# Attention phase: VectorE's layer-norm moments, expert choice and placement moved earlier in each head's step, with a new head timetable

A Trainium2 kernel in raw Bass, reviewed for correctness before it was run.

## The reference

~~~python
import numpy as np
import jax
import jax.numpy as jnp
def _softmax(x, axis=-1):
    return jax.nn.softmax(x, axis=axis)
def _gelu(x):
    return jax.nn.gelu(x, approximate=True)
def _silu(x):
    return jax.nn.silu(x)
def _sigmoid(x):
    return jax.nn.sigmoid(x)
def _layernorm(x, axis=-1, eps=1e-05):
    m = jnp.mean(x, axis=axis, keepdims=True)
    v = jnp.var(x, axis=axis, keepdims=True)
    return (x - m) / jnp.sqrt(v + eps)
def _scatter_add(tgt, idx, src, axis=0):
    return tgt.at[idx].add(src)
def _segment_sum(src, seg, n):
    return jax.ops.segment_sum(src, seg, n)
kernel_name = 'mk_macaron_d1_jaxref_r8_475aeb'
def setup_inputs(seed: int=0):
    np.random.seed(seed)
    _w = jnp.asarray
    def _L0_attn_setup():
        import jax, jax.numpy as jnp
        import numpy as np
        B, S, D = (2, 256, 256)
        H, DH, GROUPS = (16, 128, 4)
        KV = H // GROUPS
        G = GROUPS
        key = jax.random.key(seed)
        ks = jax.random.split(key, 5)
        sd = 1.0 / np.sqrt(D)
        return {'x': jax.random.normal(ks[0], (B, S, D), dtype=jnp.float32), 'Wq': jax.random.normal(ks[1], (D, H * DH), dtype=jnp.float32) * sd, 'bq': jnp.zeros((H * DH,), dtype=jnp.float32), 'Wk': jax.random.normal(ks[2], (D, KV * DH), dtype=jnp.float32) * sd, 'bk': jnp.zeros((KV * DH,), dtype=jnp.float32), 'Wv': jax.random.normal(ks[3], (D, KV * DH), dtype=jnp.float32) * sd, 'bv': jnp.zeros((KV * DH,), dtype=jnp.float32), 'Wo': jax.random.normal(ks[4], (H * DH, D), dtype=jnp.float32) * (1.0 / np.sqrt(H * DH)), 'bo': jnp.zeros((D,), dtype=jnp.float32)}
    _L0_attn_in = _L0_attn_setup()
    def _L0_ffn_setup():
        import jax, jax.numpy as jnp
        import numpy as np
        B, T, D = (2, 128, 256)
        E, K, H = (64, 4, 64)
        S, HS = (2, H * K)
        CAP = 64
        key = jax.random.key(seed)
        ks = jax.random.split(key, 9)
        scale = 0.02
        return {'x': jax.random.normal(ks[0], (B, T, D), jnp.float32), 'Wr': jax.random.normal(ks[1], (D, E), jnp.float32) * scale, 'router_bias': jnp.zeros((E,), jnp.float32), 'Wg': jax.random.normal(ks[2], (E, D, H), jnp.float32) * scale, 'Wu': jax.random.normal(ks[3], (E, D, H), jnp.float32) * scale, 'Wd': jax.random.normal(ks[4], (E, H, D), jnp.float32) * scale, 'Sg': jax.random.normal(ks[5], (S, D, HS), jnp.float32) * scale, 'Su': jax.random.normal(ks[6], (S, D, HS), jnp.float32) * scale, 'Sd': jax.random.normal(ks[7], (S, HS, D), jnp.float32) * scale}
    _L0_ffn_in = _L0_ffn_setup()
    _d = {'L0_attn_x': _L0_attn_in['x'], 'L0_attn_Wq': _L0_attn_in['Wq'], 'L0_attn_bq': _L0_attn_in['bq'], 'L0_attn_Wk': _L0_attn_in['Wk'], 'L0_attn_bk': _L0_attn_in['bk'], 'L0_attn_Wv': _L0_attn_in['Wv'], 'L0_attn_bv': _L0_attn_in['bv'], 'L0_attn_Wo': _L0_attn_in['Wo'], 'L0_attn_bo': _L0_attn_in['bo'], 'L0_ffn_Wr': _L0_ffn_in['Wr'], 'L0_ffn_router_bias': _L0_ffn_in['router_bias'], 'L0_ffn_Wg': _L0_ffn_in['Wg'], 'L0_ffn_Wu': _L0_ffn_in['Wu'], 'L0_ffn_Wd': _L0_ffn_in['Wd'], 'L0_ffn_Sg': _L0_ffn_in['Sg'], 'L0_ffn_Su': _L0_ffn_in['Su'], 'L0_ffn_Sd': _L0_ffn_in['Sd']}
    _x0 = _d['L0_attn_x']
    _d['L0_attn_x'] = jax.random.normal(jax.random.fold_in(jax.random.key(seed), 1), (8, 256, 256), dtype=_x0.dtype)
    del _x0
    return _d
def reference(L0_attn_x, L0_attn_Wq, L0_attn_bq, L0_attn_Wk, L0_attn_bk, L0_attn_Wv, L0_attn_bv, L0_attn_Wo, L0_attn_bo, L0_ffn_Wr, L0_ffn_router_bias, L0_ffn_Wg, L0_ffn_Wu, L0_ffn_Wd, L0_ffn_Sg, L0_ffn_Su, L0_ffn_Sd):
    def _L0_attn_ref(x, Wq, bq, Wk, bk, Wv, bv, Wo, bo):
        import jax, jax.numpy as jnp
        import numpy as np
        B, S, D = (2, 256, 256)
        H, DH, GROUPS = (16, 128, 4)
        KV = H // GROUPS
        G = GROUPS
        b, s, _ = x.shape
        Q = (x @ Wq + bq).reshape(b, s, KV, G, DH)
        K = (x @ Wk + bk).reshape(b, s, KV, DH)
        V = (x @ Wv + bv).reshape(b, s, KV, DH)
        scale = 1.0 / np.sqrt(DH).astype(np.float32)
        scores = jnp.einsum('bqkgd,bpkd->bkgqp', Q, K) * scale
        attn = jax.nn.softmax(scores, axis=-1)
        out = jnp.einsum('bkgqp,bpkd->bqkgd', attn, V)
        out = out.reshape(b, s, H * DH)
        return out @ Wo + bo
    def _L0_ffn_ref(x, Wr, router_bias, Wg, Wu, Wd, Sg, Su, Sd):
        import jax, jax.numpy as jnp
        import numpy as np
        B, T, D = (2, 128, 256)
        E, K, H = (64, 4, 64)
        S, HS = (2, H * K)
        CAP = 64
        Bx, Tx, Dx = x.shape
        N = Bx * Tx
        flat = x.reshape(N, Dx)
        logits = flat @ Wr + router_bias
        scores = jax.nn.softmax(logits, axis=-1)
        topk_scores, topk_idx = jax.lax.top_k(scores, K)
        topk_scores = topk_scores / topk_scores.sum(-1, keepdims=True)
        eid = topk_idx.reshape(-1)
        w = topk_scores.reshape(-1)
        tok = jnp.repeat(jnp.arange(N), K)
        oh = jax.nn.one_hot(eid, E, dtype=jnp.int32)
        pos = (jnp.cumsum(oh, axis=0) * oh).sum(-1) - 1
        valid = pos < CAP
        xb = jnp.zeros((E, CAP, Dx), x.dtype).at[eid, pos].set(flat[tok], mode='drop')
        h = jax.nn.silu(jnp.einsum('ecd,edh->ech', xb, Wg)) * jnp.einsum('ecd,edh->ech', xb, Wu)
        yb = jnp.einsum('ech,ehd->ecd', h, Wd)
        y = yb[eid, jnp.minimum(pos, CAP - 1)] * (w * valid)[:, None]
        out = jnp.zeros((N, Dx), x.dtype).at[tok].add(y)
        hs = jax.nn.silu(jnp.einsum('nd,sdh->nsh', flat, Sg)) * jnp.einsum('nd,sdh->nsh', flat, Su)
        out = out + jnp.einsum('nsh,shd->nd', hs, Sd)
        return out.reshape(Bx, Tx, Dx)
    x = L0_attn_x
    x = x + 0.5 * _L0_ffn_ref(_layernorm(x, axis=-1), L0_ffn_Wr, L0_ffn_router_bias, L0_ffn_Wg, L0_ffn_Wu, L0_ffn_Wd, L0_ffn_Sg, L0_ffn_Su, L0_ffn_Sd)
    x = x + _L0_attn_ref(_layernorm(x, axis=-1), L0_attn_Wq, L0_attn_bq, L0_attn_Wk, L0_attn_bk, L0_attn_Wv, L0_attn_bv, L0_attn_Wo, L0_attn_bo)
    x = x + 0.5 * _L0_ffn_ref(_layernorm(x, axis=-1), L0_ffn_Wr, L0_ffn_router_bias, L0_ffn_Wg, L0_ffn_Wu, L0_ffn_Wd, L0_ffn_Sg, L0_ffn_Su, L0_ffn_Sd)
    return x
_drawn_inputs = setup_inputs
def setup_inputs(seed=0):
    import zlib
    import numpy as np
    out = dict(_drawn_inputs(seed))
    spreads = {'L0_attn_bq': (0.0, 0.733),
     'L0_attn_bk': (0.0, 0.8),
     'L0_attn_bv': (0.0, 0.1),
     'L0_attn_bo': (0.0, 0.1),
     'L0_ffn_router_bias': (0.0, 0.8)}
    factors = {'L0_ffn_Wr': 8.0, 'L0_ffn_Wg': 8.0, 'L0_ffn_Wu': 8.0, 'L0_ffn_Wd': 8.0}
    for name, (base, spread) in spreads.items():
        noise = np.random.default_rng([zlib.crc32(name.encode()), seed]).standard_normal(out[name].shape)
        drawn = base * np.exp(spread * noise) if base else spread * noise
        out[name] = jnp.asarray(drawn.astype(out[name].dtype))
    for name, factor in factors.items():
        out[name] = (out[name] * factor).astype(out[name].dtype)
    return out
~~~

## The kernel before

This version passed the check below.

Parts that the change does not touch are left out, as marked.

~~~python
from contextlib import ExitStack
import concourse.bass as bass
from concourse import mybir
F32 = mybir.dt.float32
F32R = mybir.dt.float32r
BF16 = mybir.dt.bfloat16
U32 = mybir.dt.uint32
ALU = mybir.AluOpType
ACT = mybir.ActivationFunctionType
AX = mybir.AxisListType
P = 128
D = 256
C = D // P
NB = 8
S = 256
J = S // P
H, DH, KV = 16, 128, 4
GROUP = H // KV
E, K, HID, CAP = 64, 4, 64, 64
HS = 512
HC = HS // P
SCALE = float(DH) ** -0.5
EPS = 1e-5
DROPPED = 8192
SLOTS = E * CAP
ROWS = NB * S * K
NOWHERE = 2 * ROWS
TAG = 8 * SLOTS
WIDE = D + 2 * K
CREDIT = 2
DMA = 16
def at(n):
    return n + CREDIT
def settle(engine, passed):
    engine.sem_inc(passed, 1)
def split_product(pe, out, left, right, start, stop):
# ... lines 37 to 39 left out
class Memory:
    def __init__(self, nc, ctx, kept, phase, part=None):
        self.nc, self.ctx, self.kept, self.phase, self.part = nc, ctx, kept, phase, part or phase
    def sb(self, name, shape, dt=F32):
        return self.ctx.enter_context(self.nc.sbuf_tensor(f"{self.phase}_{name}", shape, dt))
    def ps(self, name, shape, dt=F32):
        return self.ctx.enter_context(self.nc.psum_tensor(f"{self.phase}_ps_{name}", shape, dt))
    def sem(self, name):
        name = f"{self.part}_{name}"
        if name not in self.kept:
            self.kept[name] = self.nc.alloc_semaphore(name)
# ... lines 51 to 53 left out
def setup_phase(nc, W, a):
    with ExitStack() as ctx:
# ... lines 56 to 64 left out
        with nc.Block() as block:
# ... lines 66 to 101 left out
            def _(dve):
# ... lines 103 to 107 left out
                dve.wait_ge(cols_done, 1)
                dve.tensor_scalar(W["bias"][:, 0:H], bias_cols[:, 0:H], SCALE, None, ALU.mult)
                dve.tensor_copy(W["bias"][:, H:25], bias_cols[:, H:25])
                dve.wait_ge(hi_done, 2)
# ... lines 112 to 127 left out
                act.activation(W["up"][0][:, :, :], raw_up[:, :, :], ACT.Copy).then_inc(hi_done, 1)
            @block.tensor
            def _(pe):
                pe.wait_ge(made, 1)
                pe.wait_ge(b_in, 4 * DMA)
                pe.transpose(bias_cols[:, 0:25], bias_rows[:, :], W["ident"][0:25, 0:25]).then_inc(cols_done, 1)
class Columns:
    def __init__(self, m, W, norm, xn, xt, bank, norm_made=False):
        self.norm_made = norm_made
        self.W, self.norm, self.xn, self.xt, self.bank = W, norm, xn, xt, bank
        self.stats = m.sb("stats", [P, J, 6])
        self.moments = m.sb("moments", [P, J, 2])
        self.variance = m.sb("variance", [P, J])
        self.minus_mean = m.sb("minus_mean", [P, J])
        self.scale_shift = m.sb("scale_shift", [P, 2, J])
        self.var_ready, self.scale_ready, self.rows_ready, self.hi_ready, self.psum, self.ready = m.sems(
            "var_ready scale_ready rows_ready hi_ready columns_psum columns_ready")
    def dve_credits(self, dve):
        dve.sem_inc(self.var_ready, CREDIT)
        dve.sem_inc(self.ready, CREDIT)
    def pool_credits(self, pool):
        pool.sem_inc(self.scale_ready, CREDIT)
    def act_credits(self, act):
        act.sem_inc(self.rows_ready, CREDIT)
        act.sem_inc(self.hi_ready, CREDIT)
    def pe_credits(self, pe):
        pe.sem_inc(self.psum, CREDIT)
    def dve_moments(self, dve, b):
        dve.wait_ge(self.scale_ready, at(b))
        settle(dve, self.W["passed_dve"])
        for j in range(J):
            dve.bn_stats(self.stats[:, j, :], self.W["x"][:, b, j, :])
        dve.drain()
        for j in range(J):
            dve.bn_aggr(self.moments[:, j, :], self.stats[:, j, :])
        dve.drain()
        dve.tensor_scalar(self.minus_mean[:, :], self.moments[:, :, 0], -1.0, None, ALU.mult)
        dve.tensor_scalar(self.variance[:, :], self.moments[:, :, 1], EPS, None, ALU.add).then_inc(self.var_ready, 1)
    def pool_scale(self, pool, b):
        pool.wait_ge(self.var_ready, at(b + 1))
        pool.tensor_tensor(self.scale_shift[:, 0, :], self.variance[:, :], self.W["half"][:, :], ALU.pow)
        pool.drain()
        pool.tensor_tensor(self.scale_shift[:, 1, :], self.minus_mean[:, :], self.scale_shift[:, 0, :], ALU.mult)
        pool.drain()
        pool.tensor_copy(self.norm[:, b, :, :], self.scale_shift[:, :, :]).then_inc(self.scale_ready, 1)
    def act_normalise(self, act, b, n):
        if not self.norm_made:
            act.wait_ge(self.scale_ready, at(b + 1))
        act.wait_ge(self.psum, at(b + 1 - min(len(self.xn), CREDIT)))
        for j in range(J):
            op = act.activation(self.xn[n][:, j, 0:D], self.W["x"][:, b, j, :], ACT.Identity,
                                scale=self.norm[:, b, 0, j:j + 1], bias=self.norm[:, b, 1, j:j + 1])
        op.then_inc(self.rows_ready, 1)
    def pe_transposes(self, pe, b, n):
        pe.wait_ge(self.rows_ready, at(b + 1))
        pe.wait_ge(self.ready, at(b))
        for c in range(C):
            for j in range(J):
                mm = pe.transpose(self.bank[:, c * S + j * P:c * S + (j + 1) * P], self.xn[n][:, j, c:D:C], self.W["ident"][:, :])
        mm.then_inc(self.psum, 1)
    def act_hi(self, act, b, u):
        act.wait_ge(self.psum, at(b + 1))
        act.activation(self.xt[u][0][:, :, :], self.bank.rearrange("p (c s) -> p c s", c=C), ACT.Copy).then_inc(self.hi_ready, 1)
    def dve_lo(self, dve, b, u):
        dve.wait_ge(self.hi_ready, at(b + 1))
        dve.tensor_tensor(self.xt[u][1][:, :, :], self.bank.rearrange("p (c s) -> p c s", c=C),
                          self.xt[u][0][:, :, :].bitcast(F32), ALU.subtract).then_inc(self.ready, 1)
class Router:
# ... lines 196 to 235 left out
    def rows_sent(self, engine, n, before):
        if not isinstance(before, int) or before > 0:
            engine.wait_ge(self.scatter_dma[n], DMA * J * K * before)
    def pe_logits_t(self, pe, b, u):
# ... lines 240 to 250 left out
    def pe_logits(self, pe, b):
        pe.wait_ge(self.logits_t_ready, at(b + 1))
        pe.wait_ge(self.slots_ready, at(b))
        settle(pe, self.W["passed_pe"])
        for j in range(J):
            mm = pe.transpose(self.ps_logits[:, j, :], self.logits_t[:, j * P:(j + 1) * P], self.W["ident"][0:E, 0:E])
        mm.then_inc(self.logits_psum, 1)
    def act_logits(self, act, b):
        act.wait_ge(self.logits_psum, at(b + 1))
        act.wait_ge(self.below_ready, at(b))
        act.activation(self.logits[:, :, :], self.ps_logits, ACT.Copy).then_inc(self.logits_ready, 1)
    def dve_choose(self, dve, b, parts=(0, 1, 2)):
        if 0 in parts:
            dve.wait_ge(self.logits_ready, at(b + 1))
            dve.wait_ge(self.expo_ready, at(b))
            settle(dve, self.W["passed_dve"])
            for j in range(J):
                dve.max(self.top[:, j, :], self.logits[:, j, :])
            dve.drain()
            for j in range(J):
                dve.max_index(self.top_at[:, j, :], self.top[:, j, :], self.logits[:, j, :])
# ... lines 272 to 281 left out
        if 2 in parts:
            dve.tensor_tensor(self.mask_half[:, :, :, :], self.chosen[:, :, 0:K // 2, :], self.chosen[:, :, K // 2:K, :], ALU.add)
            dve.drain()
            dve.tensor_tensor(self.mask[:, :, :], self.mask_half[:, :, 0, :], self.mask_half[:, :, 1, :], ALU.add).then_inc(self.mask_ready, 1)
    def act_expo(self, act, b):
        act.wait_ge(self.below_ready, at(b + 1))
        act.wait_ge(self.slots_ready, at(b))
        act.activation(self.expo[:, :, :], self.below_top[:, :, :], ACT.Exp).then_inc(self.expo_ready, 1)
    def pe_rank(self, pe, b):
# ... lines 291 to 296 left out
        mm.then_inc(self.rank_psum, 1)
    def dve_place(self, dve, b, n, before, parts=(0, 1, 2)):
        if 0 in parts:
            dve.wait_ge(self.rank_psum, at(b + 1))
# ... lines 301 to 312 left out
        if 2 in parts:
# ... lines 314 to 319 left out
            self.rows_sent(dve, n, before)
            dve.tensor_tensor(self.scatter_at[n][:, :], self.slot[:, :], self.lost[:, :], ALU.add).then_inc(self.slots_ready, 1)
            dve.scalar_tensor_tensor(out=self.columns.xn[n][:, :, D:D + K], in0=self.slot[:, :].rearrange("p (j k) -> p j k", k=K),
                                     scalar=float(self.tag), in1=self.lost[:, :].rearrange("p (j k) -> p j k", k=K),
                                     op0=ALU.add, op1=ALU.add).then_inc(self.tags_ready, 1)
            dve.tensor_tensor(self.weight_raw[:, :, :], self.expo[:, :, :], self.expo_rec[:, :].unsqueeze(2).to_broadcast([P, J, K]), ALU.mult)
            dve.drain()
# ... lines 327 to 337 left out
class Shared:
# ... lines 339 to 367 left out
    def dve_hidden(self, dve, b, half):
# ... lines 369 to 373 left out
        dve.wait_ge(self.y_psum, at(b))
        dve.tensor_tensor(self.hidden[:, q, :], self.tanh[half][:, :, :], self.ps_gu[:, q, 1, :], ALU.mult).then_inc(self.hidden_ready, 1)
    def pe_down(self, pe, b, half):
        pe.wait_ge(self.hidden_ready, at(2 * b + half + 1))
# ... lines 378 to 385 left out
    def dve_add(self, dve, b):
        dve.wait_ge(self.y_psum, at(b + 1))
        dve.scalar_tensor_tensor(out=self.W["x"][:, b, :, :], in0=self.ps_y[:, :, :], scalar=0.25,
                                 in1=self.W["x"][:, b, :, :], op0=ALU.mult, op1=ALU.add).then_inc(self.x_added, 1)
class Experts:
    QE = 4
    PAIRS = QE // 2
    QUADS = E // QE
    RING0 = 4
    SLOTS = 4
    def __init__(self, nc, ctx, W, a, layer, banks_t, banks_gu, banks_y, ring, split=None):
        m = Memory(nc, ctx, W["kept"], f"experts{layer}", "experts")
        self.W, self.a, self.split, self.layer, self.RING = W, a, split, layer, ring
        R, PAIRS, SLOTS = ring, self.PAIRS, self.SLOTS
# ... lines 400 to 493 left out
    def pe_steps(self, pe):
        W = self.W
# ... lines 496 to 539 left out
    def act_steps(self, act):
        W = self.W
# ... lines 542 to 589 left out
    def dve_steps(self, dve):
        W = self.W
# ... lines 592 to 612 left out
        def rows(i, n):
# ... lines 614 to 622 left out
            if not isinstance(i, int) or self.layer or self.RING * i + n >= self.SLOTS:
                dve.wait_ge(self.routed_dma[r], DMA * self.PAIRS * (self.slot_uses(i, n) - 1))
            dve.tensor_scalar(self.row_at[r][:, :], self.row[:, :], float(NOWHERE), None, ALU.add).then_inc(self.row_ready, 1)
        def step(i, n):
            if self.exists(i, n + 1):
# ... lines 628 to 640 left out
def first_ffn_phase(nc, W, a):
    RING = 4
# ... lines 643 to 805 left out
def last_ffn_phase(nc, W, a):
    EARLY = 6
    FETCH = 6
    POOLS = (1, 3)
    ORDER = (0, 2, 1, 4, 3, 5, 6, 7)
    LAST = NB - 1
    with ExitStack() as ctx:
# ... lines 813 to 839 left out
        with nc.Block() as block:
            @block.sync
            def _(sp):
# ... lines 843 to 848 left out
                def fetch(b):
                    sp.dma_start(gathered[b % FETCH][:, :, :].rearrange("p (j k) d -> p j (k d)", k=K),
                                 W["routed"].rearrange("(b j p k) d -> b p j (k d)", p=P, j=J, k=K)[b]
                                 ).then_inc(gather_dma[b % FETCH], DMA)
                for b in range(FETCH):
                    fetch(b)
                for b in ORDER:
                    if b in POOLS:
                        sp.wait_ge(combined_pool, POOLS.index(b) + 1)
                    else:
                        sp.wait_ge(combined, at(b + 1 - sum(p < b for p in POOLS)))
                    if b + FETCH < NB:
                        fetch(b + FETCH)
# ... lines 862 to 864 left out
            def _(pool):
# ... lines 866 to 868 left out
                for n, b in enumerate(POOLS):
                    pool.drain()
                    pool.tensor_copy(weight[:, :], W["weight"][:, b, :])
                    pool.drain()
                    pool.wait_ge(gather_dma[b % FETCH], DMA * (b // FETCH + 1))
                    pool.wait_ge(shared.x_added, at(b + 1))
                    pool_combine(pool, W, gathered[b % FETCH], weight, routed_sum, b, combined_pool)
            @block.tensor
            def _(pe):
                for part in parts:
                    part.pe_credits(pe)
                def round_(b, u, between=lambda: None):
                    shared.pe_gate_up(pe, b, u, 0)
                    if exists(b + 1):
# ... lines 883 to 900 left out
            def _(act):
                for part in parts:
                    part.act_credits(act)
                def round_(b, u, between=lambda: None):
                    shared.act_tanh(act, b, 0)
                    if exists(b + 1):
# ... lines 907 to 927 left out
            def _(dve):
                for part in parts:
                    part.dve_credits(dve)
                dve.sem_inc(combined, CREDIT)
                experts.dve_credits(dve)
                def round_(b, u, between=lambda: None, close=lambda: None):
                    shared.dve_hidden(dve, b, 0)
                    if exists(b + 1):
# ... lines 936 to 940 left out
                def routed(b):
                    dve.drain()
                    dve.wait_ge(gather_dma[b % FETCH], DMA * (b // FETCH + 1))
                    combine(dve, W, gathered[b % FETCH], b, combined)
                dve.tensor_scalar(W["own_slot"][:, :, :], W["own_slot"][:, :, :], float(TAG), None, ALU.add)
                columns1.dve_moments(dve, LAST)
                columns.dve_lo(dve, 0, 0)
                columns1.dve_lo(dve, LAST, 0)
                round_(0, 0)
                router.dve_choose(dve, LAST)
                round_(1, 1)
                router.dve_place(dve, LAST, 0, LAST)
                for b in range(2, EARLY):
                    round_(b, b % 2)
# ... lines 955 to 958 left out
                for b in own[NB - EARLY:]:
                    routed(b)
def combine(engine, W, gathered, b, done):
    for k in range(K):
        for j in range(J):
            op = engine.scalar_tensor_tensor(out=W["x"][:, b, j, :], in0=gathered[:, j * K + k, :],
                                             scalar=W["weight"][:, b, j * K + k:j * K + k + 1], in1=W["x"][:, b, j, :],
                                             op0=ALU.mult, op1=ALU.add)
        if k < K - 1:
            engine.drain()
    op.then_inc(done, 1)
def pool_combine(pool, W, gathered, weight, total, b, done):
    rows = gathered[:, :, :].rearrange("p (j k) d -> p j k d", k=K)
    pool.tensor_tensor(gathered[:, :, :], gathered[:, :, :], weight[:, :].unsqueeze(2).to_broadcast([P, J * K, D]), ALU.mult)
    pool.drain()
    pool.tensor_tensor(rows[:, :, 0:2, :], rows[:, :, 0:2, :], rows[:, :, 2:4, :], ALU.add)
    pool.drain()
    pool.tensor_tensor(total[:, :, :], rows[:, :, 0, :], rows[:, :, 1, :], ALU.add)
    pool.drain()
    pool.tensor_tensor(W["x"][:, b, :, :], W["x"][:, b, :, :], total[:, :, :], ALU.add).then_inc(done, 1)
def attention_phase(nc, W, a):
    HEADS = NB * H
    with ExitStack() as ctx:
        m = Memory(nc, ctx, W["kept"], "attn")
        m_route = Memory(nc, ctx, W["kept"], "route1")
        X = W["x"]
        gathered = m.sb("gathered", [P, J * K, D])
        weight = m.sb("weight", [P, J * K])
        routed = m.sb("routed", [P, J, D])
# ... lines 988 to 1004 left out
        ps_pt = [m.ps(f"pt{n}", [P, J, S]) for n in range(2)]
        ps_o = m.ps("o", [P, 512])
        ps_y = m.ps("y", [P, J, D])
        first_banks = [t[:, :, :].rearrange("p j s -> p (j s)") for t in (*ps_s, *ps_pt, ps_y)] + [ps_prep[:, :]]
        columns = Columns(m, W, norm, xn, xt, ps_prep[:, :])
        columns1 = Columns(m_route, W, W["norm1"], [m_route.sb("xn", [P, J, WIDE])],
                           [halves("xt", [P, C, S], m_route)], ps_prep[:, :])
        logits_bank, rank_bank = (ps_prep[:, n * J * E:(n + 1) * J * E].rearrange("p (j e) -> p j e", e=E) for n in range(2))
        router = Router(m_route, W, columns1, 1, 1, ps_prep[:, 0:S], logits_bank, rank_bank)
        parts = (columns, columns1, router)
        q_psum, s_psum, pt_psum, o_psum, y_psum, k_psum, v_psum = m.sems("q_psum s_psum pt_psum o_psum y_psum k_psum v_psum")
        q_hi, exp_ready, p1_ready, pt_hi, o_hi, k_hi, v_hi = m.sems("q_hi exp_ready p1_ready pt_hi o_hi k_hi v_hi")
        q_ready, max_ready, rec_ready, p0_ready, pt_ready, o_ready, k_ready, v_ready, x_added = m.sems(
            "q_ready max_ready rec_ready p0_ready pt_ready o_ready k_ready v_ready x_added")
        combined, bias_added, gather_dma = m.sems("combined bias_added gather_dma")
        LOOPS = NB // 2 - 1
        TWO = 2 * H
        def exists(i, c):
            return not isinstance(i, int) or 0 <= TWO * i + c < HEADS
        def next_batch(i, c):
            return c >= 0 and (not isinstance(i, int) or 2 * i + c // H + 1 < NB)
        def last_batch(i, c):
            return c >= 0 and (not isinstance(i, int) or 2 * i + c // H >= 1)
        def prep_bank(b, n):
            return first_banks[n] if isinstance(b, int) and b == 0 else ps_prep[:, :]
        def bias(first, n):
            return W["bias"][:, first + n:first + n + 1]
        MOMENTS, NORMALISE, COLUMNS, KEYS, VALUES = 4, 5, 6, 7, 12
        MOMENTS1, NORMALISE1, COLUMNS1, LOGITS_T, LOGITS, CHOOSE, RANK = 1, 2, 3, 4, 5, (5, 7, 8), 11
        def walk(engine, step):
            for c in range(-5, H):
                step(0, c)
            with engine.Fori(0, LOOPS) as i:
                for c in range(H, H + TWO):
                    step(i, c)
            for c in range(H, TWO):
                step(LOOPS, c)
        with nc.Block() as block:
            @block.sync
            def _(sp):
                with sp.Fori(0, NB) as b:
                    sp.wait_ge(combined, at(b))
                    sp.dma_start(gathered[:, :, :].rearrange("p (j k) d -> p j (k d)", k=K),
                                 W["routed"].rearrange("(b j p k) d -> b p j (k d)", p=P, j=J, k=K)[b]).then_inc(gather_dma, DMA)
            @block.gpsimd
            def _(pool):
                columns.pool_credits(pool)
                columns1.pool_credits(pool)
                pool.sem_inc(bias_added, CREDIT)
                def prepare(b):
                    pool.tensor_copy(weight[:, :], W["weight"][:, b, :])
                    pool.drain()
                    pool.wait_ge(gather_dma, DMA * (b + 1))
                    settle(pool, W["passed_pool"])
                    pool_combine(pool, W, gathered, weight, routed, b, combined)
                    norms(b)
                def norms(b):
                    columns.pool_scale(pool, b)
                    pool.wait_ge(columns.rows_ready, at(b + 1))
                    settle(pool, W["passed_pool"])
                    pool.tensor_tensor(X[:, b, :, :], X[:, b, :, :], W["bo"][:, :].unsqueeze(1).to_broadcast([P, J, D]),
                                       ALU.add).then_inc(bias_added, 1)
                pool.wait_ge(W["bo_in"], DMA)
                norms(0)
                prepare(1)
                with pool.Fori(1, NB - 2) as b:
                    columns1.pool_scale(pool, b - 1)
                    prepare(b + 1)
                    router.pool_dispatch(pool, b - 1, 0)
                columns1.pool_scale(pool, NB - 3)
                prepare(NB - 1)
                router.pool_dispatch(pool, NB - 3, 0)
                columns1.pool_scale(pool, NB - 2)
                router.pool_dispatch(pool, NB - 2, 0)
                router.rows_sent(pool, 0, NB - 1)
            @block.tensor
            def _(pe):
                for part in parts:
                    part.pe_credits(pe)
                for s in (q_psum, s_psum, pt_psum, o_psum, y_psum, k_psum, v_psum):
                    pe.sem_inc(s, CREDIT)
                def key_group(b, u, g):
                    pe.wait_ge(columns.ready, at(b + 1))
                    if not isinstance(b, int) or b > 0:
                        pe.wait_ge(k_ready, at(KV * b + g))
                    for c in range(C):
# ... lines 1091 to 1093 left out
                def value_tile(b, u, j):
                    if not isinstance(b, int) or b > 0:
                        pe.wait_ge(k_ready, at(KV * (b + 1)))
                        pe.wait_ge(v_ready, at(J * b + j))
# ... lines 1098 to 1101 left out
                def prepare(b, u, h):
                    if h == COLUMNS:
                        columns.pe_transposes(pe, b, 0)
                    if KEYS <= h < KEYS + KV:
                        key_group(b, u, h - KEYS)
                    if VALUES <= h < VALUES + J:
                        if h == VALUES and (not isinstance(b, int) or b >= 2):
                            pe.wait_ge(router.rank_read, at(b - 1))
                        value_tile(b, u, h - VALUES)
                def route(b, h):
                    if h == COLUMNS1:
                        pe.wait_ge(v_ready, at(J * (b + 2)))
                        columns1.pe_transposes(pe, b, 0)
                    if h == LOGITS_T:
                        router.pe_logits_t(pe, b, 0)
                    if h == LOGITS:
                        router.pe_logits(pe, b)
                    if h == COLUMNS:
                        pe.wait_ge(router.logits_ready, at(b + 1))
                    if h == RANK:
                        if not isinstance(b, int) or b + 2 < NB:
                            pe.wait_ge(k_ready, at(KV * (b + 3)))
                        router.pe_rank(pe, b)
# ... lines 1125 to 1164 left out
                def outputs(i, c):
# ... lines 1166 to 1169 left out
                    for j in range(J):
                        left = [x[:, j * P:(j + 1) * P] for x in ot[c % 2]]
                        right = [w[:, h, :] for w in W["wo"]]
                        for n, (l, r) in enumerate(((left[1], right[0]), (left[0], right[1]), (left[0], right[0]))):
                            mm = pe.matmul(ps_y[:, j, :], l, r, start=(h == 0 and j == 0 and n == 0),
                                           stop=(h == H - 1 and n == 2), skip_group_check=True)
                    mm.then_inc(y_psum, 1)
                def step(i, c):
# ... lines 1178 to 1181 left out
                    if exists(i, c + 4):
                        scores(i, c + 4)
                    if last_batch(i, c):
                        route(2 * i + c // H - 1, c % H)
                    if next_batch(i, c):
                        prepare(2 * i + c // H + 1, 1 - c // H % 2, c % H)
                    if exists(i, c):
# ... lines 1189 to 1195 left out
            def _(act):
                for part in parts:
                    part.act_credits(act)
                for s in (q_hi, exp_ready, p1_ready, pt_hi, o_hi, k_hi, v_hi):
                    act.sem_inc(s, CREDIT)
                def prepare(b, u, h):
                    if h == NORMALISE:
                        columns.act_normalise(act, b, 0)
                    if h == COLUMNS:
                        columns.act_hi(act, b, u)
                    if KEYS <= h < KEYS + KV:
                        g = h - KEYS
                        act.wait_ge(k_psum, at(KV * b + g + 1))
                        act.activation(keys[u][0][:, g, :], prep_bank(b, g)[:, 0:S], ACT.Identity, bias=bias(H, g)).then_inc(k_hi, 1)
                    if VALUES <= h < VALUES + J:
                        j = h - VALUES
                        act.wait_ge(v_psum, at(J * b + j + 1))
                        act.activation(vals[u][0][:, j, :], prep_bank(b, KV + j), ACT.Copy).then_inc(v_hi, 1)
                def route(b, h):
                    if h == NORMALISE1:
                        router.rows_sent(act, 0, b)
                        router.act_rows(act, b, 0)
                        columns1.act_normalise(act, b, 0)
                    if h == COLUMNS1:
                        columns1.act_hi(act, b, 0)
                    if h == LOGITS_T:
                        router.act_logits_t(act, b)
                    if h == LOGITS:
                        router.act_logits(act, b)
                    if h == CHOOSE[1] + 1:
                        router.act_expo(act, b)
                def queries(i, c):
# ... lines 1228 to 1251 left out
                    act.wait_ge(y_psum, at(k - 1))
                    act.activation(ot[c % 2][0][:, :], ps_o[:, 0:S], ACT.Identity, bias=bias(H + KV, c % H // GROUP)).then_inc(o_hi, 1)
                def step(i, c):
                    if exists(i, c):
                        outputs(i, c)
                    if exists(i, c + 3):
                        exponentials(i, c + 3)
                    if exists(i, c + 2):
                        transposed(i, c + 2)
                    if exists(i, c + 3):
                        normalised(i, c + 3)
                    if exists(i, c + 5):
                        queries(i, c + 5)
                    if last_batch(i, c):
                        route(2 * i + c // H - 1, c % H)
                    if next_batch(i, c):
                        prepare(2 * i + c // H + 1, 1 - c // H % 2, c % H)
                for h in range(H):
                    prepare(0, 0, h)
                walk(act, step)
            @block.vector
            def _(dve):
                for part in parts:
                    part.dve_credits(dve)
                for s in (q_ready, max_ready, rec_ready, p0_ready, pt_ready, o_ready, k_ready, v_ready, x_added, combined):
                    dve.sem_inc(s, CREDIT)
                def prepare(b, u, h):
                    if h == MOMENTS:
                        if isinstance(b, int) and b == 0:
                            dve.wait_ge(gather_dma, DMA)
                            combine(dve, W, gathered, b, combined)
                        dve.wait_ge(combined, at(b + 1))
                        columns.dve_moments(dve, b)
                    if h == COLUMNS:
                        columns.dve_lo(dve, b, u)
                    if KEYS <= h < KEYS + KV:
                        g = h - KEYS
                        dve.wait_ge(k_hi, at(KV * b + g + 1))
                        dve.scalar_tensor_tensor(out=keys[u][1][:, g, :], in0=prep_bank(b, g)[:, 0:S], scalar=bias(H, g),
                                                 in1=keys[u][0][:, g, :].bitcast(F32), op0=ALU.add,
                                                 op1=ALU.subtract).then_inc(k_ready, 1)
                    if VALUES <= h < VALUES + J:
                        j = h - VALUES
                        dve.wait_ge(v_hi, at(J * b + j + 1))
                        dve.tensor_tensor(vals[u][1][:, j, :], prep_bank(b, KV + j), vals[u][0][:, j, :].bitcast(F32),
                                          ALU.subtract).then_inc(v_ready, 1)
                def route(b, h):
                    if h == MOMENTS1:
                        dve.drain()
                        columns1.dve_moments(dve, b)
                    if h == COLUMNS1:
                        columns1.dve_lo(dve, b, 0)
                    if h in CHOOSE:
                        router.dve_choose(dve, b, (CHOOSE.index(h),))
                    if RANK <= h < RANK + 3:
                        router.dve_place(dve, b, 0, b, (h - RANK,))
                def maxima(i, c):
                    k = TWO * i + c
                    dve.wait_ge(s_psum, at(k + 1))
                    dve.wait_ge(exp_ready, at(k - 1))
                    dve.tensor_reduce(neg_max[c % 2][:, :], ps_s[c % 2][:, :, :], AX.X, ALU.max, negate=True).then_inc(max_ready, 1)
                def transposed(i, c):
                    k = TWO * i + c
                    dve.wait_ge(pt_hi, at(k + 1))
                    dve.tensor_tensor(prob_t[c % 2][1][:, :, :], ps_pt[c % 2][:, :, :],
                                      prob_t[c % 2][0][:, :, :].bitcast(F32), ALU.subtract).then_inc(pt_ready, 1)
                def queries(i, c):
                    k = TWO * i + c
                    dve.wait_ge(q_hi, at(k + 1))
                    dve.scalar_tensor_tensor(out=qt[c % 2][1][:, :], in0=ps_q[:, 0:S], scalar=bias(0, c % H),
                                             in1=qt[c % 2][0][:, :].bitcast(F32), op0=ALU.add,
                                             op1=ALU.subtract).then_inc(q_ready, 1)
                def normalised(i, c):
                    k = TWO * i + c
                    dve.wait_ge(exp_ready, at(k + 1))
                    dve.wait_ge(p1_ready, at(k - 1))
                    dve.reciprocal(row_rec[c % 2][:, :], row_sum[c % 2][:, :]).then_inc(rec_ready, 1)
                    dve.drain()
                    dve.tensor_scalar(prob[c % 2][:, 0, :], prob[c % 2][:, 0, :], row_rec[c % 2][:, 0:1], None, ALU.mult).then_inc(p0_ready, 1)
                def outputs(i, c):
                    k = TWO * i + c
                    dve.wait_ge(o_hi, at(k + 1))
                    dve.scalar_tensor_tensor(out=ot[c % 2][1][:, :], in0=ps_o[:, 0:S], scalar=bias(H + KV, c % H // GROUP),
                                             in1=ot[c % 2][0][:, :].bitcast(F32), op0=ALU.add,
                                             op1=ALU.subtract).then_inc(o_ready, 1)
                def step(i, c):
                    if exists(i, c):
                        outputs(i, c)
                    if exists(i, c + 3):
                        normalised(i, c + 3)
                    if exists(i, c + 2):
                        transposed(i, c + 2)
                    if exists(i, c + 5):
                        queries(i, c + 5)
                    if exists(i, c + 4):
                        maxima(i, c + 4)
                    if last_batch(i, c):
                        route(2 * i + c // H - 1, c % H)
                    if next_batch(i, c):
                        prepare(2 * i + c // H + 1, 1 - c // H % 2, c % H)
                    if c >= 0 and c % H == H - 1:
                        b = 2 * i + c // H
                        dve.wait_ge(bias_added, at(b + 1))
                        dve.wait_ge(y_psum, at(H * (b + 1)))
                        dve.tensor_tensor(X[:, b, :, :], ps_y[:, :, :], X[:, b, :, :], ALU.add).then_inc(x_added, 1)
                for h in range(H):
                    prepare(0, 0, h)
                walk(dve, step)
def macaron(nc, a):
    with ExitStack() as ctx:
        kept = {}
        m = Memory(nc, ctx, kept, "all")
        def halves(name, shape, m=m):
            return [m.sb(f"{name}_{part}", shape, F32R) for part in ("hi", "lo")]
        W = {
            "kept": kept,
            "mask_sum": m.sb("mask_sum", [P, E], BF16),
            "x": m.sb("x", [P, NB, J, D]),
            "gate": halves("gate", [P, C, HS]),
            "up": halves("up", [P, C, HS]),
            "router": halves("router", [P, C, P]),
            "shared_down": m.sb("shared_down", [P, HC, D]),
            "bo": m.sb("bo", [P, D]),
            "bias": m.sb("bias", [P, 25]),
            "ident": m.sb("ident", [P, P]),
            "before": m.sb("before", [P, P], BF16),
            "ones": m.sb("ones", [P, P], BF16),
            "first_slot_of": m.sb("first_slot_of", [P, E]),
            "half": m.sb("half", [P, J]),
            "own_slot": m.sb("own_slot", [P, Experts.QUADS, Experts.PAIRS]),
            "row_of": m.sb("row_of", [P, NB, J, K]),
            "weight": m.sb("weight", [P, NB, J * K]),
            "norm1": m.sb("norm1", [P, NB, 2, J]),
            "passed_pe": m.sem("passed_pe"),
            "passed_pool": m.sem("passed_pool"),
            "passed_dve": m.sem("passed_dve"),
            "x_in": m.sem("x_in"),
            "x_rest_in": m.sem("x_rest_in"),
# ... lines 1390 to 1393 left out
            "slot_x": nc.dram_tensor("slot_x", (SLOTS, WIDE), F32, kind="Internal").ap(),
            "routed": nc.dram_tensor("routed", (ROWS, D), F32, kind="Internal").ap(),
            "raw_wq": nc.dram_tensor("raw_wq", (D, H * DH), F32, kind="Internal").ap(),
            "raw_wo": nc.dram_tensor("raw_wo", (H * DH, D), F32, kind="Internal").ap(),
# ... lines 1398 to 1407 left out
_INS = ["L0_attn_x", "L0_attn_Wq", "L0_attn_bq", "L0_attn_Wk", "L0_attn_bk", "L0_attn_Wv", "L0_attn_bv", "L0_attn_Wo",
        "L0_attn_bo", "L0_ffn_Wr", "L0_ffn_router_bias", "L0_ffn_Wg", "L0_ffn_Wu", "L0_ffn_Wd", "L0_ffn_Sg", "L0_ffn_Su",
        "L0_ffn_Sd"]
def kernel(**inputs):
# ... lines 1412 to 1416 left out
    for name in _INS:
        x = _np.ascontiguousarray(inputs[name])
        arrays[f"in_{name}"] = x
        args[name] = nc.dram_tensor(f"in_{name}", x.shape, mybir.dt.from_np(x.dtype), kind="ExternalInput").ap()
    args["out"] = nc.dram_tensor("out_0", arrays["in_L0_attn_x"].shape, F32, kind="ExternalOutput").ap()
# ... lines 1422 to 1425 left out
~~~

## The change

The attention walk interleaves 16 heads per batch with two side jobs: preparing the next batch's keys and values, and routing the finished batch to the second FFN's experts. The change splits `dve_moments` into two parts. It runs the moments, the expert choice and the slot placement right after `outputs` in VectorE's step, ahead of the softmax work. The head numbers are retimed to match, so that Pool, ScalarE and TensorE get their inputs sooner and each step carries a smaller piece of side work.

~~~diff
--- before.py
+++ after.py
@@ -151,19 +151,21 @@
         act.sem_inc(self.rows_ready, CREDIT)
         act.sem_inc(self.hi_ready, CREDIT)
     def pe_credits(self, pe):
         pe.sem_inc(self.psum, CREDIT)
-    def dve_moments(self, dve, b):
-        dve.wait_ge(self.scale_ready, at(b))
-        settle(dve, self.W["passed_dve"])
-        for j in range(J):
-            dve.bn_stats(self.stats[:, j, :], self.W["x"][:, b, j, :])
-        dve.drain()
-        for j in range(J):
-            dve.bn_aggr(self.moments[:, j, :], self.stats[:, j, :])
-        dve.drain()
-        dve.tensor_scalar(self.minus_mean[:, :], self.moments[:, :, 0], -1.0, None, ALU.mult)
-        dve.tensor_scalar(self.variance[:, :], self.moments[:, :, 1], EPS, None, ALU.add).then_inc(self.var_ready, 1)
+    def dve_moments(self, dve, b, parts=(0, 1)):
+        if 0 in parts:
+            dve.wait_ge(self.scale_ready, at(b))
+            settle(dve, self.W["passed_dve"])
+            for j in range(J):
+                dve.bn_stats(self.stats[:, j, :], self.W["x"][:, b, j, :])
+            dve.drain()
+        if 1 in parts:
+            for j in range(J):
+                dve.bn_aggr(self.moments[:, j, :], self.stats[:, j, :])
+            dve.drain()
+            dve.tensor_scalar(self.minus_mean[:, :], self.moments[:, :, 0], -1.0, None, ALU.mult)
+            dve.tensor_scalar(self.variance[:, :], self.moments[:, :, 1], EPS, None, ALU.add).then_inc(self.var_ready, 1)
     def pool_scale(self, pool, b):
         pool.wait_ge(self.var_ready, at(b + 1))
         pool.tensor_tensor(self.scale_shift[:, 0, :], self.variance[:, :], self.W["half"][:, :], ALU.pow)
         pool.drain()
@@ -1028,10 +1030,10 @@
         def prep_bank(b, n):
             return first_banks[n] if isinstance(b, int) and b == 0 else ps_prep[:, :]
         def bias(first, n):
             return W["bias"][:, first + n:first + n + 1]
-        MOMENTS, NORMALISE, COLUMNS, KEYS, VALUES = 4, 5, 6, 7, 12
-        MOMENTS1, NORMALISE1, COLUMNS1, LOGITS_T, LOGITS, CHOOSE, RANK = 1, 2, 3, 4, 5, (5, 7, 8), 11
+        MOMENTS, NORMALISE, COLUMNS, KEYS, VALUES = 4, 6, 6, 7, 13
+        MOMENTS1, NORMALISE1, COLUMNS1, LOGITS_T, LOGITS, CHOOSE, RANK = 0, 1, 2, 3, 4, (6, 7, 8), 11
         def walk(engine, step):
             for c in range(-5, H):
                 step(0, c)
             with engine.Fori(0, LOOPS) as i:
@@ -1275,14 +1277,8 @@
                     part.dve_credits(dve)
                 for s in (q_ready, max_ready, rec_ready, p0_ready, pt_ready, o_ready, k_ready, v_ready, x_added, combined):
                     dve.sem_inc(s, CREDIT)
                 def prepare(b, u, h):
-                    if h == MOMENTS:
-                        if isinstance(b, int) and b == 0:
-                            dve.wait_ge(gather_dma, DMA)
-                            combine(dve, W, gathered, b, combined)
-                        dve.wait_ge(combined, at(b + 1))
-                        columns.dve_moments(dve, b)
                     if h == COLUMNS:
                         columns.dve_lo(dve, b, u)
                     if KEYS <= h < KEYS + KV:
                         g = h - KEYS
@@ -1294,18 +1290,26 @@
                         j = h - VALUES
                         dve.wait_ge(v_hi, at(J * b + j + 1))
                         dve.tensor_tensor(vals[u][1][:, j, :], prep_bank(b, KV + j), vals[u][0][:, j, :].bitcast(F32),
                                           ALU.subtract).then_inc(v_ready, 1)
+                def prepare_early(b, h):
+                    if h == MOMENTS:
+                        if isinstance(b, int) and b == 0:
+                            dve.wait_ge(gather_dma, DMA)
+                            combine(dve, W, gathered, b, combined)
+                        dve.wait_ge(combined, at(b + 1))
+                    if MOMENTS <= h < MOMENTS + 2:
+                        columns.dve_moments(dve, b, (h - MOMENTS,))
+                def route_early(b, h):
+                    if MOMENTS1 <= h < MOMENTS1 + 2:
+                        columns1.dve_moments(dve, b, (h - MOMENTS1,))
+                    if h in CHOOSE:
+                        router.dve_choose(dve, b, (CHOOSE.index(h),))
+                    if RANK < h <= RANK + 3:
+                        router.dve_place(dve, b, 0, b, (h - RANK - 1,))
                 def route(b, h):
-                    if h == MOMENTS1:
-                        dve.drain()
-                        columns1.dve_moments(dve, b)
                     if h == COLUMNS1:
                         columns1.dve_lo(dve, b, 0)
-                    if h in CHOOSE:
-                        router.dve_choose(dve, b, (CHOOSE.index(h),))
-                    if RANK <= h < RANK + 3:
-                        router.dve_place(dve, b, 0, b, (h - RANK,))
                 def maxima(i, c):
                     k = TWO * i + c
                     dve.wait_ge(s_psum, at(k + 1))
                     dve.wait_ge(exp_ready, at(k - 1))
@@ -1336,8 +1340,12 @@
                                              op1=ALU.subtract).then_inc(o_ready, 1)
                 def step(i, c):
                     if exists(i, c):
                         outputs(i, c)
+                    if last_batch(i, c):
+                        route_early(2 * i + c // H - 1, c % H)
+                    if next_batch(i, c):
+                        prepare_early(2 * i + c // H + 1, c % H)
                     if exists(i, c + 3):
                         normalised(i, c + 3)
                     if exists(i, c + 2):
                         transposed(i, c + 2)
@@ -1354,8 +1362,9 @@
                         dve.wait_ge(bias_added, at(b + 1))
                         dve.wait_ge(y_psum, at(H * (b + 1)))
                         dve.tensor_tensor(X[:, b, :, :], ps_y[:, :, :], X[:, b, :, :], ALU.add).then_inc(x_added, 1)
                 for h in range(H):
+                    prepare_early(0, h)
                     prepare(0, 0, h)
                 walk(dve, step)
 def macaron(nc, a):
     with ExitStack() as ctx:
~~~

## The check

The check is the build for the chip, then a run in the instruction-level simulator with its race detector on. The run must end, and the outputs must be finite and agree with the reference within bounds. The ways it can end:

A. it passes
B. a data race: two accesses to the same memory (SBUF, PSUM or DRAM) that nothing orders, a PSUM bank conflict among them
C. a semaphore race: a wait that different increments can meet, or an increment or clear that is not ordered with a wait and can change what the wait sees
D. deadlock or hang: instructions wait on each other for ever, whether the build finds the cycle, the simulator stops, or the run times out
E. NaN or inf turns up in an output or on the way
F. wrong values: finite, but they differ from the reference by more than the check allows
G. a read of memory that was never written or still holds another tile's data, or an access out of bounds
H. the build refuses the kernel: no space, an operand or instruction that the hardware rules do not allow, or a check of the builder such as low-precision accumulation
I. the chip stops the program with an error

## The review, before the run

**Pool and ScalarE handshakes.** Routing batch b starts with `columns1.dve_moments` part 0 at h=0 and part 1 at h=1. Part 1 raises `var_ready`, Pool raises `scale_ready`, and ScalarE normalises at h=1 after its softmax work. TensorE transposes at h=2, and logits follow at h=3 and h=4. Each wait names an earlier point in another engine's program, so no cycle appears. For the next batch, moments run at h=4 and h=5. `NORMALISE` and `COLUMNS` are both 6, and ScalarE's `prepare` tests `NORMALISE` first, so `act_hi` does not wait on rows that are still to be made.

**Counts.** Both parts of `dve_moments` run once per batch, so `var_ready` still rises by one. Placement runs at h=12, 13, 14 and choice at h=6, 7, 8. All of these are below 16, also for batch 6, which is routed during batch 7. `act_expo` at h=8 follows choice part 1 at h=7. In the prologue, `prepare_early(0, h)` runs the combine at h=4 and the aggregate at h=5, and `prepare(0, 0, h)` runs `dve_lo` at h=6.

**The bank `ps_prep`.** Order by h: transposes for routing (2), logits (3, 4), transposes for keys (6), keys (7–10), rank (11), values (13, 14).
- h=2 waits `v_ready` at J*(b+2).
- h=6 waits `logits_ready`.
- Rank waits `k_ready`.
- Values wait `rank_read` at(b-1), which is the routed batch plus one.

Placement part 0 is at h=12 and part 1 at h=13, right after `outputs`. Old values at 12 against placement at 11 and 12 had the same spacing. This looks safe.

**SBUF reuse between parts.** `stats` is drained at the end of part 0. `variance` and `minus_mean` are protected by the `scale_ready` wait in part 0, earlier on the same queue. Choice and placement run back to back in other phases, so they must carry their own drains.

**`X` between VectorE's own instructions.** This deserves the least trust. At h=15 the step ends with `dve.tensor_tensor(X[:, b, :, :], ps_y[:, :, :], X[:, b, :, :], ALU.add).then_inc(x_added, 1)`. The next step, h=0, runs `outputs(i, c)` and then `route_early`, whose `bn_stats` reads `W["x"][:, b, j, :]` of that same batch. With c=16, the add writes `X[:, 0]` at c=15 and `bn_stats` reads `X[:, 0]` one VectorE instruction later. At c=32 the pair sits in straight-line code inside the loop.

The old `route` had `dve.drain()` ahead of `columns1.dve_moments`, and it sat at h=1, after `normalised`, which also drains. The new code deletes the explicit drain and also moves the read ahead of `normalised` at h=0. No drain is left between write and read.

Semaphores do not replace it:
- `dve.wait_ge(self.scale_ready, at(b))` concerns Pool's work for batch b-1.
- `settle` only increments `passed_dve`.
- `o_hi` for c=16 descends from ScalarE, `o_psum` and `y_psum` at(k-1), none of which needs `x_added`. The natural user of `x_added`, TensorE's first output-projection matmul of the new batch, needs `o_ready`, which VectorE raises only in that same `outputs`.

The Trainium skill's VectorE page says that queue order and the automatic pipeline flush do not make a same-engine read-after-write safe. It also reports that one intervening op hid the effect on silicon, so values may well be right. A detector that asks for an ordering edge would still object. The kernel's habits suggest that it does: `bn_stats`, `bn_stats`, drain, `bn_aggr`, `bn_aggr` already has an op between each pair, and `combine` and `dve_choose` drain in the same pattern.

The other `bn_stats` site, for the next batch, follows `dve.wait_ge(combined, at(b + 1))` and is ordered, even in the prologue where VectorE itself combines.

**Numerics and build.** Arithmetic, shapes and dtypes are unchanged, and no new buffer is allocated.

Chances: A 21%, B 66%, C 2%, D 5%, E 1%, F 3%, G 1%, H 1%, I 0%.

Forecast: B.

## The result

The version failed with a data race.

~~~text
RaceCondition: Single-core race (core 0)
READ(all_x) without proper synchronization with prior op WRITE(all_x) which is DVE instruction #594, but this READ is only synchronized with DVE instructions through #589.
Prior Instruction I-7758 : DVE TensorTensor wait:S[attn_y_psum]>=18 out=[dt.float32@all_x_set:[[4096, 128], [1, 512]]] in=[dt.float32@attn_ps_y_set:[[512, 128], [1, 512]], dt.float32@all_x_set:[[4096, 128], [1, 512]]] op=AluOpType.add  update:S[attn_x_added]++1
Current Instruction I-7776 : DVE BNStats out=[dt.float32@route1_stats_set:[[12, 128], [1, 6]]] in=[dt.float32@all_x_set:R[DVE_tmp_7781][[4096, 128], [1, 256]]] 
~~~

## The repair

A later version passed the same check. Against the failing version:

~~~diff
--- before.py
+++ after.py
@@ -1294,18 +1294,20 @@
                 def prepare_early(b, h):
                     if h == MOMENTS:
                         if isinstance(b, int) and b == 0:
                             dve.wait_ge(gather_dma, DMA)
                             combine(dve, W, gathered, b, combined)
                         dve.wait_ge(combined, at(b + 1))
                     if MOMENTS <= h < MOMENTS + 2:
                         columns.dve_moments(dve, b, (h - MOMENTS,))
                 def route_early(b, h):
+                    if h == MOMENTS1:
+                        dve.drain()
                     if MOMENTS1 <= h < MOMENTS1 + 2:
                         columns1.dve_moments(dve, b, (h - MOMENTS1,))
                     if h in CHOOSE:
                         router.dve_choose(dve, b, (CHOOSE.index(h),))
                     if RANK < h <= RANK + 3:
                         router.dve_place(dve, b, 0, b, (h - RANK - 1,))
                 def route(b, h):
                     if h == COLUMNS1:
                         columns1.dve_lo(dve, b, 0)
~~~

## Why

**The fault.** VectorE reads its own write of `X` with no ordering between the two. The write ends the step at c % 16 = 15: `dve.tensor_tensor(X[:, b, :, :], ps_y[:, :, :], X[:, b, :, :], ALU.add).then_inc(x_added, 1)`. The read is in the next step, at h = 0, where `MOMENTS1` now falls: `dve.bn_stats(self.stats[:, j, :], self.W["x"][:, b, j, :])`, called from `route_early`.

**Which trip.** The message shows the prior instruction waiting for `S[attn_y_psum]>=18`. The code waits `at(H * (b + 1))`, which is 16(b+1) + 2, so 18 means b = 0. That add is in `step(0, 15)`, before the loop. The reading `BNStats` takes its address from a register, so it is in the loop. Batch 0 is read there as `2 * i + c // H - 1` with i = 0 and c = 16, on the first trip. The message does not show whether it is the j = 0 or the j = 1 instruction.

**What stands between.** After the add, VectorE runs `outputs(i, c)` for c = 16, then the wait and the increment at the head of `dve_moments`.
- The `o_hi` wait leads back to ScalarE's work, not to `x_added`.
- `dve.wait_ge(self.scale_ready, at(b))` asks for at(0) = 2, which the credits already give.
- `settle` increments `passed_dve` and waits for nothing.

No drain lies on this path. In the old code the read sat at h = 1. By then two `normalised` calls, each with a `dve.drain()`, had run after the add, and `route` added its own drain. The change removed the explicit drain and moved the read ahead of `normalised`.

**The number 589.** If waits are not counted, the last four before the add in `step(0, 15)` are `maxima`, `queries`, `transposed`, and the `tensor_scalar` of `normalised`. With the add at #594 these are #593 down to #590. That puts #589 at the drain of `normalised`, or at its `reciprocal` if drains are not counted. Coverage ending inside that `normalised` fits the message. How the tool numbers waits and drains is not shown, so the match is a fit and not a proof.

The same pair of lines recurs for batches 1 to 6: write at c = 31, 47 or the next trip's equivalent, and read at c = 32 or c = 16. The tool reported one pair. The others follow from the code.

**The repair.** It adds `if h == MOMENTS1:` and `dve.drain()` at the head of `route_early`. The drain lies after the add and before the first `bn_stats`, on the same queue, for every routed batch. The Trainium skill's PSUM page describes a drain as waiting for the engine to go fully idle, so this is a real ordering and not merely a silenced check. Nothing else differs between the failing and the passing version. The new head numbers, the split of `dve_moments` and the moved choice and placement were all kept, so none of them alone caused the failure, although the move to h = 0 took away the incidental drains.

**Not settled.** A version with the early read and the drain elsewhere, or with the read left at h = 1 and no explicit drain, was not run.

## On a chip

Harm on a chip is possible but not shown: a stale read would give wrong layer-norm statistics for the second FFN. The Trainium skill's VectorE page measured stale same-engine reads between consecutive instructions with no semaphore, and found that one intervening VectorE instruction removed them. Here the `scalar_tensor_tensor` of `outputs` intervenes, so the chip may well give right values, though nothing shown measures this pair of instructions.

## The review in hindsight

The review was right, in both letter and place. The deciding step was to follow VectorE's queue across the step boundary: "the add writes `X[:, 0]` at c=15 and `bn_stats` reads `X[:, 0]` one VectorE instruction later". It then showed that both the explicit `dve.drain()` and the drain inside `normalised` had gone from between the two. The tool named exactly that pair, for batch 0.

It also tested whether semaphores could stand in for the drain, going through `scale_ready`, `settle` and `o_hi` one by one. That closed the main way the code could have passed. The second `bn_stats` site was correctly cleared through `dve.wait_ge(combined, at(b + 1))`. No real flaw shows in the steps that bear on the outcome.

## What to carry to other kernels

When work on one engine is moved to another place in its step, list the drains and waits that lay between each read and the last write of the same bytes, including drains inside unrelated helpers, and check which are still there. Queue order on VectorE does not order a read after a write; look for an explicit drain between the two, or a semaphore wait that leads back to the write. Check the boundary from the last trip's tail to the next trip's head, because a read moved to the front of a step meets the write at the end of the step before.
